# State-space scan followed by an eight-expert mixture with a capacity limit

A Trainium2 kernel in Tile, and a series of changes to it. Each change is traced through the code, then its result is given.

The front takes 16 sequences of 512 tokens two at a time: `project` multiplies them on TensorE into PSUM, `recur` runs the recurrence with `tensor_tensor_scan` on VectorE, and `outputs(q)` stores four statistics and 256 values per token in the DRAM tile `row_d`. Routing gives tokens slots: `inv1` lists the slots of nine pair groups taken from the first half of the tokens, and `inv_g` those of 23 pair groups and seven single groups. The list `order` names the 39 groups, and each step gathers its rows by indirect DMA from the GpSimd queue, normalises and transposes them, applies one expert's weights from one of three `ws` slots, and leads to rows scattered into `out`. The second routing and the capacity mask are generators that `fill()` advances between matmuls according to the estimate in `lead`. Tile derives the semaphores from the reads and writes of the tiles and gives each tile a slot at its first write.

## The inputs

The reference program's inputs, by name, type and shape:

~~~text
L0_attn_u: float32 [16, 512, 256]
L0_attn_log_lambda: float32 [64]
L0_attn_B_w: float32 [64, 256]
L0_attn_C_w: float32 [256, 64]
L0_attn_D: float32 [256]
L0_ffn_waff: float32 [8, 256]
L0_ffn_W1: float32 [8, 256, 1024]
L0_ffn_b1: float32 [8, 1024]
L0_ffn_W2: float32 [8, 1024, 256]
L0_ffn_b2: float32 [8, 256]
L0_ffn_affinity_threshold: float32 []
~~~

## The kernel

This version passes the check below. Parts that the changes do not touch are left out, as marked.

~~~python
from contextlib import ExitStack
import concourse.bass as bass
import concourse.tile as tile
from concourse import mybir
from concourse._compat import with_exitstack
from concourse.masks import make_identity
F32 = mybir.dt.float32
BF16 = mybir.dt.bfloat16
I32 = mybir.dt.int32
AF = mybir.ActivationFunctionType
ALU = mybir.AluOpType
AX = mybir.AxisListType
P = 128
B, S, D = 16, 512, 256
NS = 64
NE = 8
NF = 1024
NC = S // P
NT = B * NC
NTOK = B * S
ND = D // P
NFC = NF // P
HB = B // 2
HT = NT // 2
HTOK = NTOK // 2
PAIR = 2 * P
NP1 = 9
NP2 = (NTOK - NP1 * PAIR) // PAIR
NSING = (NTOK - NP1 * PAIR + NE * (P - 1)) // P - 2 * NP2
NG2 = NP2 + NSING
NHI1 = 2 * NP1
NHI2 = 2 * NP2 + NSING
WROW = ND * NF + NFC * D + NFC
NST = 4
ROW = NST + D
FAR = 16384.0
BIG = 8192.0
LN_EPS = 1e-5
AFF_EPS = 1e-9
MIN_CAPACITY = 4.0
CH = 8
# ... lines 42 to 57 left out
):
    nc = tc.nc
    PSUM = bass.MemoryType.PSUM
    dram = ctx.enter_context(tc.tile_pool(name="dram", bufs=1, space=bass.MemoryType.DRAM))
    row_d = dram.tile([NTOK, ROW], F32, name="row_d")
    st_d = dram.tile([HTOK, NST], F32, name="st_d")
    z_d = dram.tile([NE, D], F32, name="z_d")
    x_rows = x.rearrange("b s d -> (b s) d")
    const = ctx.enter_context(tc.tile_pool(name="const", bufs=1))
    wpool = ctx.enter_context(tc.tile_pool(name="wpool", bufs=3))
    xsp = ctx.enter_context(tc.tile_pool(name="xs", bufs=3))
    hid = ctx.enter_context(tc.tile_pool(name="hid", bufs=2))
    held = ctx.enter_context(tc.tile_pool(name="held", bufs=NP1))
    ps_x = ctx.enter_context(tc.tile_pool(name="ps_x", bufs=1, space=PSUM))
    ps_h = ctx.enter_context(tc.tile_pool(name="ps_h", bufs=2, space=PSUM))
    ps_o = ctx.enter_context(tc.tile_pool(name="ps_o", bufs=1, space=PSUM))
    ps_f = ctx.enter_context(tc.tile_pool(name="ps_f", bufs=1, space=PSUM))
    ps_m = ctx.enter_context(tc.tile_pool(name="ps_m", bufs=1, space=PSUM))
    front_pools = ExitStack()
    fcon = front_pools.enter_context(tc.tile_pool(name="fcon", bufs=1))
    ident = const.tile([P, P], F32, name="ident")
    make_identity(nc, ident)
    ones = const.tile([P, P], F32, name="ones")
    nc.gpsimd.memset(ones, 1.0)
    wcat = fcon.tile([P, ND, NS + NE], F32, name="wcat")
    cw_sb = fcon.tile([P, D], F32, name="cw_sb")
    d_sb = const.tile([P, D], F32, name="d_sb")
    lam = const.tile([P, 1], F32, name="lam")
    thr_sb = const.tile([P, 1], F32, name="thr_sb")
    b1_sb = const.tile([P, NE, NFC], F32, name="b1_sb")
    b2_sb = const.tile([NE, D], F32, name="b2_sb")
# ... lines 89 to 97 left out
    def iota(pattern, name, mult=0, base=0, dt=F32):
        t = const.tile([P] + [n for _, n in pattern], dt, name=name)
        nc.gpsimd.iota(t, pattern, base=base, channel_multiplier=mult, allow_small_or_imprecise_dtypes=True)
        return t
    nc.scalar.activation(lam, lam, AF.Exp, scale=-1.0)
    nc.vector.tensor_scalar_add(lam, lam, 1.0)
    nc.vector.reciprocal(lam, lam)
    ones_s = const.tile([P, S], F32, name="ones_s")
    nc.vector.memset(ones_s, 1.0)
    lam_all = fcon.tile([P, S], F32, name="lam_all")
    nc.vector.tensor_scalar(lam_all, ones_s, lam, None, ALU.mult)
    wide = fcon.tile([P, 2, ND, P], F32, name="wide")
    nc.vector.memset(wide, 0.0)
    wmean = fcon.tile([P, NS + NE], F32, name="wmean")
    wn = const.tile([P, NE], F32, name="wn")
    with tc.tile_pool(name="ps_w", bufs=1, space=PSUM) as ps_w:
        pw = ps_w.tile([P, 2, NS + NE], F32, name="pw")
# ... lines 115 to 121 left out
        wsq = fcon.tile([P, ND, NE], F32, name="wsq")
# ... lines 123 to 125 left out
        wss = const.tile([P, NE], F32, name="wss")
        nc.vector.tensor_copy(wss, pw[:, 1, :NE])
        wr = const.tile([P, NE], F32, name="wr")
# ... lines 129 to 134 left out
    iota_e = iota([[1, NE]], "iota_e", base=-NE)
    iota_g = iota([[1, NP2]], "iota_g")
    iota_lo = iota([[1, P]], "iota_lo", dt=BF16)
    iota_hi = iota([[1, NHI2]], "iota_hi", dt=BF16)
    ones_b = const.tile([P, P], BF16, name="ones_b")
    nc.vector.tensor_copy(ones_b, ones)
    tri = const.tile([P, P], BF16, name="tri")
# ... lines 142 to 144 left out
    vals = const.tile([P, 2, HT, 2], BF16, name="vals")
# ... lines 146 to 148 left out
    v_f = const.tile([P, 1], F32, name="v_f")
# ... lines 150 to 157 left out
    mvr = const.tile([P, B, NC, NST], F32, name="mvr")
    eps4 = const.tile([P, 1], F32, name="eps4")
    nc.vector.memset(eps4, 0.25 * LN_EPS)
    numr = const.tile([P, S], F32, name="numr")
    aff = const.tile([P, 2, NC, HB, NE], F32, name="aff")
    disp = const.tile([P, 2, HT, NE], BF16, name="disp")
    rank = const.tile([P, 2, NE, HT], F32, name="rank")
    base1 = const.tile([P, NE], F32, name="base1")
    lo1 = const.tile([P, NT, P], BF16, name="lo1")
    pt1 = const.tile([P, HT, 2, NHI1], BF16, name="pt1")
    lo = const.tile([P, 2, HT], F32, name="lo")
    n1 = const.tile([P, NE], F32, name="n1")
    p1 = const.tile([P, NE], F32, name="p1")
    inv1 = const.tile([P, NHI1], I32, name="inv1")
    inv_g = const.tile([P, NHI2], I32, name="inv_g")
    inv_s = const.tile([P, NHI2], I32, name="inv_s")
    gei1 = const.tile([P, NP1], I32, name="gei1")
    gei2 = const.tile([P, NG2], I32, name="gei2")
    mslot1 = const.tile([P, NHI1], F32, name="mslot1")
    mslot2 = const.tile([P, NHI2], F32, name="mslot2")
    call = const.tile([P, D], F32, name="call")
    lead = [0.0]
    def pe(work):
        lead[0] += work
    def dve(work):
        lead[0] -= work
    NQ = B // 2
    xts, x4s, burs, hTs, halfs, prss, rows_out = {}, {}, {}, {}, {}, {}, {}
    def load(q, xt2=None, x4=None):
        xts[q] = xt2 or fx.tile([P, 2, ND, S], F32, name="xt2", bufs=2)
        def transposed():
            nc.sync.dma_start(out=xts[q], in_=xt[q].rearrange("p (h dc s) -> p h dc s", h=2, dc=ND))
        if q > 0:
            transposed()
        for h in range(2):
            t = x4[h] if x4 else fx.tile([P, NC, D], F32, name="x4", bufs=4)
            nc.sync.dma_start(out=t, in_=x[2 * q + h].rearrange("(p c) d -> p c d", p=P))
            x4s[q, h] = t
        if q == 0:
            transposed()
    def project(q):
        bur = burs[q] = held.tile([P, S], F32, name="bur", tag="y")
        for h in range(2):
            pb = (ps_f, ps_m)[h].tile([P, S], F32, name="pb", tag="fm"[h])
            pe(1.9)
            m = P if h else NS + NE
            for dc in range(ND):
                nc.tensor.matmul(
                    out=pb[:m, :],
                    lhsT=wide[:, h, dc, :m],
                    rhs=xts[q][:, h, dc, :],
                    start=(dc == 0),
                    stop=(dc == ND - 1),
                )
            rows = slice(h * NS, (h + 1) * NS)
            nrow = (1 - h) * NS
            npart = fin.tile([P, S], F32, name="npart", bufs=2)
            nc.scalar.copy(npart[nrow : nrow + NE, :], pb[nrow : nrow + NE, :])
            k = 2 * q + h
            queue = nc.gpsimd if q < NQ // 2 else nc.scalar
            queue.dma_start(out=numr[k * NE : (k + 1) * NE, :], in_=npart[nrow : nrow + NE, :])
            nc.scalar.copy(bur[rows, :], pb[rows, :])
    def moments(q):
        for h in range(2):
            st = fin.tile([P, NC, 6], F32, name="st", bufs=2)
            for c in range(NC):
                nc.vector.bn_stats(out=st[:, c, :], in_=x4s[q, h][:, c, :])
            for c in range(NC):
                nc.vector.bn_aggr(out=mvr[:, 2 * q + h, c, 0:2], in_=st[:, c, :])
            dve(1.8)
    def roots(q, n=1):
        r0 = fin.tile([P, 2 * n, NC], F32, name=f"r0{n}", bufs=2)
        r2 = fin.tile([P, 2 * n, NC], F32, name=f"r2{n}", bufs=2)
        var = mvr[:, 2 * q : 2 * (q + n), :, 1]
        nc.scalar.activation(r0, var, AF.Sqrt, scale=0.25, bias=eps4)
        nc.scalar.activation(mvr[:, 2 * q : 2 * (q + n), :, 3], var, AF.Sqrt)
        nc.vector.tensor_scalar(r2, var, 0.25, 0.25 * LN_EPS, ALU.mult, ALU.add)
        halfs[q] = r0, r2
    def inverses(q, n=1):
        r0, r2 = halfs[q]
        r1 = fin.tile([P, 2 * n, NC], F32, name=f"r1{n}", bufs=2)
        nc.vector.reciprocal(r1, r0)
        nc.vector.tensor_mul(r1, r1, r2)
        nc.vector.tensor_add(r1, r1, r0)
        nc.vector.reciprocal(mvr[:, 2 * q : 2 * (q + n), :, 2], r1)
        if q < NQ // 2:
            nc.scalar.dma_start(
                out=st_d[2 * q * S : 2 * (q + 1) * S, :].rearrange("(b p c) k -> p b (c k)", b=2, p=P),
                in_=mvr[:, 2 * q : 2 * (q + 1), :, :].rearrange("p b c k -> p b (c k)"),
            )
    def scaled(q):
        prs = ps_f.tile([P, NC, P], F32, name="prs", tag="f")
        pe(1.1)
        for c in range(NC):
            for h in range(2):
                nc.tensor.matmul(
                    out=prs[h * NS : (h + 1) * NS, c, :],
                    lhsT=mvr[:, 2 * q + h, c, 2:3].to_broadcast([P, NS]),
                    rhs=ident,
                    start=True,
                    stop=True,
                )
        prss[q] = prs
    def recur(q):
        dve(2.4)
        bur = burs[q].rearrange("n (p c) -> n c p", c=NC)
        nc.vector.tensor_mul(bur, bur, prss[q])
        hT = hTs[q] = fin.tile([P, S], F32, name="hT", bufs=2)
        nc.vector.tensor_tensor_scan(
            out=hT, data0=lam_all, data1=burs[q], initial=0.0, op0=ALU.mult, op1=ALU.add
        )
    def outputs(q, parts=(0, 1)):
        hTc = hTs[q].rearrange("n (p c) -> n c p", c=NC)
        if 0 in parts:
            rows_out[q] = [fin.tile([P, NC, ROW], F32, name="yrow", bufs=4) for h in range(2)]
            for h in range(2):
                nc.scalar.copy(rows_out[q][h][:, :, 0:NST], mvr[:, 2 * q + h, :, :])
        for c2 in parts:
            pe(1.5)
            py = [ps_y.tile([P, 2, D], F32, name=f"py{h}") for h in range(2)]
            for k in range(2):
                c = 2 * c2 + k
                for h in range(2):
                    rows = slice(h * NS, (h + 1) * NS)
                    nc.tensor.matmul(
                        out=py[h][:, k, :], lhsT=hTc[rows, c, :], rhs=cw_sb[rows, :], start=True, stop=True
                    )
            for h in range(2):
                nc.scalar.copy(rows_out[q][h][:, 2 * c2 : 2 * c2 + 2, NST:], py[h])
        if 1 in parts:
            for h in range(2):
                b = 2 * q + h
                nc.scalar.dma_start(
                    out=row_d[b * S : (b + 1) * S, :].rearrange("(p c) d -> p c d", p=P), in_=rows_out[q][h]
                )
    def urgent():
        return tc.high_priority()
    def small(pool, name, n=NE):
        return pool.tile([P, n], F32, name=name)
    def shifted(pool, name, v, add, bits):
        i = pool.tile([P, NE], I32, name=f"{name}_i")
        r = small(pool, name)
        nc.vector.tensor_scalar(i, v, float(add), None, ALU.add)
        nc.vector.tensor_single_scalar(i, i, bits, ALU.logical_shift_right)
        nc.vector.tensor_copy(r, i)
        return r
    def summed(pool, name, v):
        r = small(pool, name)
        nc.vector.tensor_tensor_scan(
            out=r, data0=ones_s[:, :NE], data1=v, initial=0.0, op0=ALU.mult, op1=ALU.add
        )
        return r
    known = {}
    def ranks(hf, rt, banks, tags):
        shape = [P, NC, HB]
        full = [P, HT, NE]
        def stat(k):
            return mvr[:, hf * HB : (hf + 1) * HB, :, k].rearrange("p b c -> p c b")
        xi = rt.tile(shape, F32, name="xi")
        nc.vector.tensor_scalar_max(xi, stat(3), 1e-30)
        nc.vector.reciprocal(xi, xi)
        nc.vector.tensor_mul(xi, xi, stat(1))
        yield 0.8
        nc.vector.tensor_add(xi, xi, stat(3))
        nc.vector.tensor_mul(xi, xi, stat(2))
        den = rt.tile(full, F32, name="den", tag="den")
# ... lines 324 to 336 left out
            stat(2).unsqueeze(3).to_broadcast([P, NC, HB, NE]),
            ALU.mult,
        )
        yield 0.5
        pn = banks[0].tile([P, NC, HB * NE], F32, name="pn", tag=tags[0])
        rows = slice(hf * HB * NE, (hf + 1) * HB * NE)
        numc = numr.rearrange("k (p c) -> k c p", c=NC)
        for c in range(NC):
            nc.tensor.transpose(pn[:, c, :], numc[rows, c, :], ident[rows, rows])
        yield None
        aff3 = aff[:, hf].rearrange("p c b e -> p (c b) e")
        nc.vector.tensor_tensor(aff3, den, pn.rearrange("p c (b e) -> p (c b) e", e=NE), ALU.mult)
        if hf:
            known["affinities"] = True
        best = rt.tile([P, HT], F32, name="best")
        bneg = rt.tile(full, F32, name="bneg", tag="bneg")
        nc.vector.tensor_reduce(best, aff3, AX.X, ALU.max)
        yield 1.0
        e_neg3 = iota_e.unsqueeze(1).to_broadcast(full)
        nc.vector.tensor_tensor(bneg, aff3, best.unsqueeze(2).to_broadcast(full), ALU.is_equal)
        nc.vector.tensor_mul(bneg, bneg, e_neg3)
        yield 1.0
        nc.vector.tensor_reduce(best, bneg, AX.X, ALU.min)
        nc.vector.tensor_tensor(disp[:, hf], best.unsqueeze(2).to_broadcast(full), e_neg3, ALU.is_equal)
        yield 1.0
        yield None
        by_e = disp[:, hf].rearrange("p t e -> p e t")
        pr = banks[1].tile([P, 2, NE, HT], F32, name="pp", tag=tags[1])
        nc.tensor.matmul(out=pr[:, 1], lhsT=ones_b, rhs=by_e, start=True, stop=True)
        nc.tensor.matmul(out=pr[:, 0], lhsT=tri, rhs=by_e, start=True, stop=True)
        yield None
        run = rt.tile([P, NE, HT], F32, name="run")
# ... lines 369 to 376 left out
        ex = rt.tile([P, NE, HT], F32, name="ex")
# ... lines 378 to 386 left out
    def experts_of(rt, tag, g_e, ge_i, ends):
        for g0, n, end in ends:
            ge = rt.tile([P, n, NE], F32, name=f"ge{tag}{g0}")
            nc.vector.tensor_tensor(
                ge,
                end.unsqueeze(1).to_broadcast([P, n, NE]),
                iota_g[:, :n].unsqueeze(2).to_broadcast([P, n, NE]),
                ALU.is_le,
            )
            nc.vector.tensor_reduce(g_e[:, g0 : g0 + n], ge, AX.X, ALU.add)
        nc.vector.tensor_scalar_min(ge_i, g_e, float(NE - 1))
    def halves(rt, tag, slot, n):
        s_i = rt.tile([P, n], I32, name=f"s_i{tag}")
        hi = rt.tile([P, n], F32, name=f"hi{tag}")
        nc.vector.tensor_copy(s_i, slot)
        nc.vector.tensor_single_scalar(s_i, s_i, 7, ALU.logical_shift_right)
        nc.vector.tensor_copy(hi, s_i)
        return hi
    def low_rows(hf, t0):
        nc.vector.tensor_tensor(
            lo1[:, hf * HT + t0 : hf * HT + t0 + CH, :],
            iota_lo.unsqueeze(1).to_broadcast([P, CH, P]),
            lo[:, hf, t0 : t0 + CH].unsqueeze(2).to_broadcast([P, CH, P]),
            ALU.is_equal,
        )
    def first_routing(rt):
# ... lines 413 to 430 left out
        slot = rt.tile(shape, F32, name="slot1")
        far = rt.tile(shape, F32, name="far1")
# ... lines 433 to 436 left out
        pos = rt.tile([P, HT], F32, name="pos1")
# ... lines 438 to 442 left out
        eq = rt.tile([P, HT, NHI1], BF16, name="eq1")
# ... lines 444 to 453 left out
        pv = ps_o.tile([P, 2, NHI1], F32, name="pv1", tag="po")
# ... lines 455 to 470 left out
    def second_routing(rt, pt2, ps):
# ... lines 472 to 480 left out
        more = small(rt, "more", 1)
        nc.vector.tensor_scalar(more, q_end[:, NE - 1 : NE], -1.0, float(NP2), ALU.mult, ALU.add)
        one = small(rt, "one")
        nc.vector.scalar_tensor_tensor(
# ... lines 485 to 495 left out
        npf = small(rt, "npf")
        nc.vector.tensor_scalar(npf, p_0, -1.0, float(NP2), ALU.mult, ALU.add)
        nc.vector.scalar_tensor_tensor(out=npf, in0=npf, scalar=0.0, in1=np_e, op0=ALU.max, op1=ALU.min)
        rest = small(rt, "rest")
# ... lines 500 to 512 left out
        nc.vector.tensor_sub(jump, s_end, ns_e)
        nc.vector.tensor_scalar(jump, jump, float(P), float(PAIR * NP2), ALU.mult, ALU.add)
        nc.vector.tensor_sub(jump, jump, lim)
        offs = [small(rt, f"off2{hf}") for hf in range(2)]
# ... lines 517 to 521 left out
        g_e = small(rt, "g_e2", NG2)
        experts_of(rt, "b", g_e, gei2, ((0, NP2, p_end), (NP2, NSING, s_end)))
        yield 1.4
        pos = rt.tile([P, 2, HT], F32, name="pos2")
        for hf in range(2):
            shape = [P, NE, HT]
            def over(v):
                return v.unsqueeze(2).to_broadcast(shape)
            slot = rt.tile(shape, F32, name="slot2", tag="den")
            far = rt.tile(shape, F32, name="far2", tag="bneg")
# ... lines 532 to 550 left out
        pv = ps.tile([P, 2, NHI2], F32, name="pv2", tag="m")
        def numbers(t0):
            for t in range(t0, t0 + CH):
                nc.tensor.matmul(
                    out=pv.rearrange("p k h -> p (k h)"),
                    lhsT=lo1[:, t, :],
                    rhs=pt2[:, t].rearrange("p k h -> p (k h)"),
                    start=(t == 0),
                    stop=(t == NT - 1),
                )
        for t0 in range(0, NT, CH):
            ts = slice(t0, t0 + CH)
            eq = rt.tile([P, CH, NHI2], BF16, name="eq2", tag="mp", bufs=2)
# ... lines 564 to 569 left out
            for k in range(2):
                nc.vector.tensor_tensor(
                    pt2[:, ts, k, :], eq, vals2[:, ts, k].unsqueeze(2).to_broadcast([P, CH, NHI2]), ALU.mult
                )
            if t0 > 0:
                numbers(t0 - CH)
            yield 1.7
            if t0 >= HT:
                low_rows(1, t0 - HT)
                yield 1.2
        yield None
        numbers(NT - CH)
        yield None
        token = small(rt, "token2", NHI2)
        none = small(rt, "none", NHI2)
        nc.vector.tensor_scalar(token, pv[:, 1, :], 256.0, None, ALU.mult)
        nc.vector.tensor_tensor(token, token, pv[:, 0, :], ALU.add)
        nc.vector.tensor_scalar(none, pv[:, 1, :], 0.5, FAR, ALU.is_lt, ALU.mult)
        nc.vector.tensor_copy(inv_g, token)
        nc.vector.tensor_tensor(inv_s, token, none, ALU.add)
        known["slots"] = True
        yield 1.0
    def bias_shares(zp):
        gb = zp.tile([P, NE * (NFC * NE + 1)], F32, name="gb")
        nc.vector.memset(gb, 0.0)
        nc.scalar.activation(
            gb.rearrange("p (e k) -> p e k", e=NE)[:, :, : NFC * NE].rearrange("p e (c m) -> p e c m", m=NE)[:, :, :, 0],
            b1_sb,
            AF.Gelu,
        )
        fold = zp.tile([P, NE], F32, name="fold")
        nc.vector.tensor_add(fold, ident[:, 0:NE], ident[:, 32 : 32 + NE])
        nc.vector.tensor_add(fold, fold, ident[:, 64 : 64 + NE])
        crow = zp.tile([P, D], F32, name="crow")
        nc.vector.memset(crow, 0.0)
        pz = ps_f.tile([P, 2, D], F32, name="pz", tag="f")
        w2 = {}
        def load_w2(i):
            e, c = divmod(4 * i, NFC)
            w2[i] = zp.tile([P, 4, D], F32, name="w2s", bufs=2)
            k = ND * NF + c * D
            nc.sync.dma_start(
                out=w2[i], in_=w[e * P : (e + 1) * P, k : k + 4 * D].rearrange("p (c d) -> p c d", c=4)
            )
        def products(i):
            for c in range(4):
                m = 4 * i + c
                j = m % 3
                e = m // NFC
                nc.tensor.matmul(
                    out=pz[32 * j : 32 * j + NE, 0, :],
                    lhsT=gb[:, m * NE + 0 : (m + 1) * NE],
                    rhs=w2[i][:, c, :],
                    start=(m < 3),
                    stop=(m >= NE * NFC - 3),
                )
        def shares():
            for j in range(3):
                nc.scalar.copy(crow[32 * j : 32 * j + NE, :], pz[32 * j : 32 * j + NE, 0, :])
            pca = ps_f.tile([P, 2, D], F32, name="pca", tag="f")
            nc.tensor.matmul(out=pca[:, 0, :], lhsT=ones, rhs=crow, start=True, stop=False)
            nc.tensor.matmul(out=pca[:, 0, :], lhsT=ones[:NE, :], rhs=b2_sb, start=False, stop=True)
            nc.tensor.matmul(out=pca[:NE, 1, :], lhsT=fold, rhs=crow, start=True, stop=True)
            nc.scalar.copy(call, pca[:, 0, :])
            z8 = zp.tile([NE, D], F32, name="z8")
            nc.scalar.copy(z8, pca[:NE, 1, :])
            nc.scalar.dma_start(out=z_d, in_=z8)
        return load_w2, products, shares
    def behind(transfer, event):
        if event is not None:
            tc.add_manual_dep(
                transfer.ins,
                event.ins.name,
                mybir.DependencyInfo(mybir.DependencyClass.Sync, mybir.DependencyReason.DATA),
                reason="begun where the queues have room",
            )
    def gather(t, src, idx, event=None):
        begun = nc.gpsimd.indirect_dma_start(
            out=t, out_offset=None, in_=src, in_offset=bass.IndirectOffsetOnAxis(ap=idx, axis=0)
        )
        behind(begun, event)
    def expert(g, gei):
        return nc.sync.value_load(gei[0:1, g : g + 1], min_val=0, max_val=NE - 1)
    def weights(e, event=None):
        ws = wpool.tile([P, WROW], F32, name="ws", tag="ws")
        behind(nc.sync.dma_start(out=ws, in_=w[bass.ds(e * P, P), :]), event)
        return ws
    def bias_row(e):
        zb = fp.tile([P, D], F32, name="zb", bufs=3)
        nc.sync.dma_start(out=zb, in_=z_d[bass.ds(e, 1), :].to_broadcast([P, D]))
        return zb
    def turned(xn, n, px_pool):
        px = px_pool.tile([P, ND, PAIR], F32, name="px", tag="px")
        for dc in range(ND):
            for s in range(n):
                nc.tensor.transpose(px[:, dc, s * P : (s + 1) * P], xn[:, s, dc * P : (dc + 1) * P], ident)
        xsT = hid.tile([P, ND, PAIR], F32, name="xsT")
        pe(0.35 * n)
        dve(0.1 + 0.3 * n)
        return xsT, nc.vector.tensor_copy(xsT[:, :, : n * P], px[:, :, : n * P])
    def hidden(ws, xsT, n, po_pool, between):
# ... lines 671 to 674 left out
        hs = hid.tile([P, NFC, PAIR], F32, name="hs", tag="hs")
        for c2 in range(NFC // 2):
            ph = ps_h.tile([P, 2, PAIR], F32, name="ph", tag="ph")
# ... lines 678 to 693 left out
        po = po_pool.tile([P, 2, D], F32, name="po", tag="po")
# ... lines 695 to 707 left out
    def rows_of(src_x, src_row, inv, k0, n, events, stats_only=False):
        if stats_only:
            xs = xsp.tile([P, 2, D], F32, name="xs")
            yr = xsp.tile([P, 2, NST], F32, name="st")
        else:
            xs = fp.tile([P, 2, D], F32, name="sums", bufs=7)
            yr = fp.tile([P, 2, ROW], F32, name="yr", bufs=4)
        def get(what):
            for s in range(n):
                k = slice(k0 + s, k0 + s + 1)
                event = events[what] if s == 0 else None
                if what == 0:
                    gather(xs[:, s, :], src_x, inv[:, k], event)
                elif stats_only:
                    gather(yr[:, s, :], st_d, inv[:, k], event)
                else:
                    gather(yr[:, s, :], src_row, inv[:, k], event)
        return xs, yr, get
    def normal(xs, st, n):
        xn = xsp.tile([P, 2, D], F32, name="xn", bufs=2)
        dve(0.45 * n)
        for s in range(n):
            event = nc.vector.tensor_scalar(
                xn[:, s, :], xs[:, s, :], st[:, s, 0:1], st[:, s, 2:3], ALU.subtract, ALU.mult
            )
        return xn, event
    def rests(xs, yr, xn, n):
        v = fp.tile([P, 2, D], F32, name="v", tag="v")
        dve(0.2 + 1.2 * n)
        def over(t):
            return t.unsqueeze(1).to_broadcast([P, n, D])
        r = xs[:, :n, :]
        nc.vector.tensor_add(r, r, yr[:, :n, NST:])
        nc.vector.tensor_tensor(v[:, :n, :], xn[:, :n, :], over(d_sb), ALU.mult)
        nc.vector.tensor_add(r, r, v[:, :n, :])
        nc.vector.tensor_tensor(r, r, over(call), ALU.add)
    def finish(zb, y, r, inv, mslot, k0, n):
        v = fp.tile([P, 2, D], F32, name="w", tag="v")
# ... lines 746 to 749 left out
        for s in range(n):
            nc.vector.scalar_tensor_tensor(
                out=r[:, s, :], in0=v[:, s, :], scalar=mslot[:, k0 + s : k0 + s + 1], in1=r[:, s, :],
                op0=ALU.mult, op1=ALU.add,
            )
            put = nc.gpsimd.indirect_dma_start(
                out=out,
                out_offset=bass.IndirectOffsetOnAxis(ap=inv[:, k0 + s : k0 + s + 1], axis=0),
                in_=r[:, s, :],
                in_offset=None,
                bounds_check=NTOK - 1,
                oob_is_err=False,
            )
            tc.declare_no_dep(put.ins, group="rows", reason="a token has one slot, and so one writer")
            tc.add_to_no_dep_group("rows", put.ins)
    def capacity(mk):
        while "affinities" not in known:
            yield None
        affc = mk.tile([P, NC, P], F32, name="affc", tag="affc")
        nc.vector.tensor_copy(
            affc.rearrange("p c (h k) -> p h c k", h=2), aff.rearrange("p h c b e -> p h c (b e)")
        )
        yield 0.8
        cap = small(mk, "cap", 1)
        col = small(mk, "col", 1)
        nc.vector.tensor_reduce(col, aff.rearrange("p h c b e -> p (h c b e)"), AX.X, ALU.add)
        yield 0.8
        yield None
        pa = ps_f.tile([P, S], F32, name="pa", tag="f")
        for c in range(NC):
            nc.tensor.transpose(pa[:, c * P : (c + 1) * P], affc[:, c, :], ident)
        row = known["row"] = mk.tile([P, S], F32, name="row")
        nc.vector.tensor_copy(row.rearrange("k (p c) -> k c p", c=NC), pa.rearrange("k (c p) -> k c p", c=NC))
        yield 0.8
        yield None
        pm = ps_f.tile([P, 1], F32, name="pm", tag="f")
        nc.tensor.matmul(out=pm, lhsT=ones, rhs=col, start=True, stop=True)
        yield None
        nc.vector.tensor_scalar(cap, pm, 1.0 / (NT * P * NE), thr_sb, ALU.mult, ALU.subtract)
        nc.scalar.activation(cap, cap, AF.Exp, scale=-1.0)
        yield 0.2
        yield None
        yield None
        nc.vector.tensor_scalar_add(cap, cap, 1.0)
        nc.vector.reciprocal(cap, cap)
        nc.vector.tensor_scalar_mul(cap, cap, float(S))
        cap_i = mk.tile([P, 1], I32, name="cap_i")
        nc.vector.tensor_copy(cap_i, cap)
        yield 0.8
        cap_r = small(mk, "cap_r", 1)
        nc.vector.tensor_copy(cap_r, cap_i)
        above = small(mk, "above", 1)
        nc.vector.tensor_tensor(above, cap_r, cap, ALU.is_gt)
        nc.vector.tensor_sub(cap, cap_r, above)
        nc.vector.tensor_scalar(cap, cap, MIN_CAPACITY, float(S), ALU.max, ALU.min)
        known["capacity"] = cap
        yield 0.8
    def capacity_mask(mk, pt2):
        while "capacity" not in known:
            yield None
        row, cap = known["row"], known["capacity"]
        junk = mk.tile([P, S], F32, name="junk")
        cnt = mk.tile([P, 1], F32, name="cnt")
        plus = mk.tile([P, 1], F32, name="plus")
        sgn = mk.tile([P, 1], F32, name="sgn")
        kth = mk.tile([P, 1], F32, name="kth")
        tmp1 = mk.tile([P, 1], F32, name="tmp1")
        nc.vector.tensor_scalar(junk, row, 0.0, None, ALU.is_ge, ALU.add, accum_out=cnt)
        nc.vector.tensor_tensor(plus, cnt, cap, ALU.is_ge)
        yield 1.0
        nc.vector.tensor_scalar(sgn, plus, 2.0, -1.0, ALU.mult, ALU.add)
        nc.vector.tensor_scalar(tmp1, cap, 2.0, -float(S + 1), ALU.mult, ALU.add)
        nc.vector.tensor_mul(tmp1, tmp1, plus)
        nc.vector.tensor_sub(kth, tmp1, cap)
        nc.vector.tensor_scalar_add(kth, kth, float(S + 1))
        yield 1.0
        srow = mk.tile([P, S], F32, name="srow", tag="srow")
        nc.vector.tensor_scalar(srow, row, sgn, None, ALU.mult)
        found = mk.tile([P, 1], I32, name="found")
        cand = mk.tile([P, 1], I32, name="cand")
        take = mk.tile([P, 1], I32, name="take")
# ... lines 831 to 840 left out
        least = mk.tile([P, 1], F32, name="least")
        nc.vector.tensor_mul(least, found.bitcast(F32), sgn)
        sel = mk.tile([P, S], F32, name="sel")
        nc.vector.tensor_scalar(sel, row, least, None, ALU.is_gt, ALU.add, accum_out=cnt)
        nc.vector.tensor_sub(tmp1, cap, cnt)
        yield 1.2
        tie = mk.tile([P, S], F32, name="tie", tag="affc")
        nc.vector.tensor_scalar(tie, row, least, None, ALU.is_equal)
        yield 0.5
        nc.vector.tensor_tensor_scan(
            out=junk, data0=ones_s, data1=tie, initial=0.0, op0=ALU.mult, op1=ALU.add
        )
        yield 1.3
        nc.vector.scalar_tensor_tensor(
            out=junk, in0=junk, scalar=tmp1, in1=tie, op0=ALU.is_le, op1=ALU.mult
        )
        yield 0.8
        nc.vector.tensor_add(sel, sel, junk)
        yield 0.8
        yield None
        while "slots" not in known:
            yield None
        ps_s = ps_m.tile([P, S], F32, name="ps_s", tag="m")
        selc = sel.rearrange("k (p c) -> k c p", c=NC)
        for c in range(NC):
            nc.tensor.transpose(ps_s[:, c * P : (c + 1) * P], selc[:, c, :], ident)
        yield None
        own = mk.tile([P, 2, NC, HB * NE], F32, name="own", tag="srow")
        nc.vector.tensor_tensor(
            own,
            disp.rearrange("p h (c b) e -> p h c (b e)", c=NC),
            ps_s.rearrange("p (c h k) -> p h c k", c=NC, h=2),
            ALU.mult,
        )
        yield 1.2
        mtok = mk.tile([P, NT], F32, name="mtok")
        nc.vector.tensor_reduce(mtok, own.rearrange("p h c (b e) -> p (h c b) e", e=NE), AX.X, ALU.add)
        yield 0.8
        for tag, pt, nt, nhi, mslot in (("1", pt1, HT, NHI1, mslot1), ("2", pt2, NT, NHI2, mslot2)):
            pk = ps_m.tile([P, nhi], F32, name=f"pk{tag}", tag="m")
            def held_back(t0, mp):
                for t in range(t0, t0 + CH):
                    nc.tensor.matmul(
                        out=pk, lhsT=lo1[:, t, :], rhs=mp[:, t - t0, :], start=(t == 0), stop=(t == nt - 1)
                    )
            mps = {}
            for t0 in range(0, nt, CH):
                ts = slice(t0, t0 + CH)
                mp = mps[t0] = mk.tile([P, CH, nhi], BF16, name="mp", tag="mp", bufs=2)
# ... lines 890 to 892 left out
                if t0 > 0:
                    held_back(t0 - CH, mps[t0 - CH])
                yield 0.2 + 0.01 * nhi
            yield None
            held_back(nt - CH, mps[nt - CH])
            yield None
            nc.vector.tensor_single_scalar(mslot, pk, 0.0, ALU.is_gt)
            yield 0.2
    PE, DVE, ACT, POOL, SP = (e.engine for e in (nc.tensor, nc.vector, nc.scalar, nc.gpsimd, nc.sync))
    HQ = NQ // 2
    order = list(range(NP1))
    for g in range(NP2):
        order.append(NP1 + g)
        if g % 3 == 1 and g // 3 < NSING - 1:
            order.append(NP1 + NP2 + g // 3)
    order.append(NP1 + NP2 + NSING - 1)
    steps = NP1 + NG2
    assert len(order) == steps
    AHEAD = 3
    EARLY = 4
    wss, rows, xns, xsTs, zbs, held_y = {}, {}, {}, {}, {}, {}
    events = {}
    def span(i):
        g = order[i] - NP1
        return (2 * i, 2) if g < 0 else (2 * g, 2) if g < NP2 else (NP2 + g, 1)
    def gathered(i, what, event):
        if i >= steps:
            return
        if what == 0:
            two = [None, None]
            if i < NP1:
                rows[i] = (*rows_of(x_rows, row_d[:HTOK, :], inv1, *span(i), two, stats_only=True), two)
            else:
                rows[i] = (*rows_of(x_rows, row_d, inv_g, *span(i), two), two)
        rows[i][3][what] = event
        rows[i][2](what)
    def normed(i):
        if i < steps:
            with urgent():
                xns[i], events[i, "xn"] = normal(*rows[i][:2], span(i)[1])
    def summed_up(i):
        if NP1 <= i < steps:
            rests(*rows[i][:2], xns[i], span(i)[1])
    def turn(i, pool):
        if i < steps:
            with urgent():
                xsTs[i], events[i, "xsT"] = turned(xns[i], span(i)[1], pool)
    def fetched(i, event=None):
        if i < NP1:
            wss[i] = weights(expert(i, gei1), event)
        elif i < steps:
            wss[i] = weights(expert(order[i] - NP1, gei2), event)
    def keep(i, po):
        held_y[i] = held.tile([P, 2, D], F32, name="y", tag="y")
        nc.scalar.copy(held_y[i], po)
    dealt = []
    def fill():
        waiting = []
        while lead[0] > 0 and len(waiting) < len(dealt):
            for work in dealt:
                if work not in waiting:
                    break
            done = next(work, "end")
            if done == "end":
                dealt.remove(work)
            elif done is None:
                waiting.append(work)
            else:
                dve(done)
        lead[0] = min(lead[0], 0.0)
    def drained():
        while dealt:
            lead[0] = 1.0
            fill()
    front_x = ExitStack()
    with front_pools:
        fin = front_pools.enter_context(tc.tile_pool(name="fin", bufs=2))
        ps_y = front_pools.enter_context(tc.tile_pool(name="ps_y", bufs=1, space=PSUM))
        with tc.manual_schedule(engines={PE, DVE, ACT, POOL, SP}):
            fx = front_x.enter_context(tc.tile_pool(name="fx", bufs=2, side="right"))
            rt1 = front_x.enter_context(tc.tile_pool(name="rt1", bufs=1, side="right"))
            for q in range(HQ + 2):
                load(q)
            x_late = wpool.tile([P, WROW], F32, name="x_late", tag="ws")
            late = [
                dict(
                    xt2=hid.tile([P, 2, ND, S], F32, name="xt_late", tag="hs"),
# ... lines 980 to 985 left out
            ]
            load(HQ + 2, **late[0])
            for q in range(HQ):
                project(q)
                moments(q)
                roots(q)
                if q > 0:
                    scaled(q - 1)
                    recur(q - 1)
                inverses(q)
                if q > 1:
                    outputs(q - 2)
            routing = first_routing(rt1)
            for meanwhile in (
                lambda: outputs(HQ - 2),
                lambda: None,
                lambda: (project(HQ), project(HQ + 1)),
            ):
                while next(routing) is not None:
                    pass
                meanwhile()
            for _ in routing:
                pass
            fetched(0)
            load(HQ + 3, **late[1])
            gathered(0, 0, None)
            gathered(0, 1, None)
            scaled(HQ - 1)
            recur(HQ - 1)
            outputs(HQ - 1)
            moments(HQ)
            roots(HQ)
            project(HQ + 2)
            inverses(HQ)
            scaled(HQ)
            normed(0)
            turn(0, ps_x)
            fetched(1, events[0, "xn"])
            gathered(1, 0, events[0, "xn"])
            gathered(1, 1, events[0, "xsT"])
            recur(HQ)
            moments(HQ + 1)
            normed(1)
            lead[0] = 0.0
            for i in range(EARLY):
                def between(stage, event):
                    if i == 0 and stage in (1, 3):
                        gathered(2, stage // 2, event)
                    if stage in ((4, 5) if i == 0 else (1, 3)):
                        gathered(i + AHEAD, int(stage in (3, 5)), event)
                    if stage == (3 if i == 0 else 1):
                        turn(i + 1, ps_x)
                    if stage == 0 and i > 0:
                        scaled(HQ + i)
                        recur(HQ + i)
                    if stage in (2, 3):
                        outputs(HQ + i, (stage - 2,))
                    if i == 0 and stage == 5:
                        project(HQ + 3)
                po = hidden(wss[i], xsTs[i], 2, ps_o, between)
                fetched(i + 2)
                keep(i, po)
                if i == 0:
                    moments(HQ + 2)
                    moments(HQ + 3)
                    normed(2)
                    roots(HQ + 1, 3)
                    inverses(HQ + 1, 3)
                    front_x.close()
                    mk = ctx.enter_context(tc.tile_pool(name="mk", bufs=1, side="right", reuse_waits="tile"))
                    pt2 = mk.tile([P, NT, 2, NHI2], BF16, name="pt2")
                    dealt += [capacity(mk), second_routing(mk, pt2, ps_m), capacity_mask(mk, pt2)]
                else:
                    normed(i + 2)
    with (
        tc.tile_pool(name="fp", bufs=2, reuse_waits="tile") as fp,
        tc.tile_pool(name="ps_x2", bufs=1, space=PSUM) as ps_x2,
        tc.tile_pool(name="ps_o2", bufs=1, space=PSUM) as ps_o2,
    ):
        pieces = NE * NFC // 4
        NW = 4
        held_rows = {}
        with tc.manual_schedule(engines={PE, DVE, POOL, SP}):
            load_w2, products, shares = bias_shares(mk)
            load_w2(0)
            load_w2(1)
            for i in range(EARLY, steps):
                j, turn_of = divmod(i - NP1 - 1, 3)
                if not 0 <= j < NP1:
                    turn_of = None
                if i == NP1:
                    drained()
                if i >= NP1:
                    zbs[i] = bias_row(expert(order[i] - NP1, gei2))
                if turn_of == 2:
                    zb1 = bias_row(expert(j, gei1))
# ... lines 1082 to 1084 left out
                def between(stage, event):
# ... lines 1086 to 1088 left out
                    if stage == 3:
                        gathered(i + AHEAD, 1, event)
                    if stage == 3 + n and turn_of in (0, 1):
                        if turn_of == 0:
                            held_rows[j] = rows_of(x_rows, row_d, inv1, 2 * j, 2, [event, None])
                        held_rows[j][2](turn_of)
                    k = {0: 0, 2: 1, 4: 2, 5: 3}.get(stage, NW) + NW * (i - EARLY)
                    if stage in (0, 2, 4, 5) and k < pieces:
                        products(k)
                        pe(1.1)
# ... lines 1099 to 1120 left out
def kernel(**inputs):
# ... lines 1122 to 1124 left out
    def flat(name):
        return _np.asarray(inputs[name])
# ... lines 1127 to 1145 left out
    for name, a in given.items():
        a = _np.ascontiguousarray(a)
        arrays[f"in_{name}_dram"] = a
        args.append(
            nc.dram_tensor(f"in_{name}_dram", a.shape, mybir.dt.from_np(a.dtype), kind="ExternalInput").ap()
        )
    out = nc.dram_tensor("out_0_dram", (NTOK, D), F32, kind="ExternalOutput").ap()
# ... lines 1153 to 1157 left out
~~~

## The check

Each version is built for the chip and then run in the instruction-level simulator with its race detector on. The run must end, and the outputs must be finite and agree with the reference within bounds. A version can fail by a data race (a PSUM bank conflict among them), a semaphore race, a deadlock, NaN or inf, wrong values, a read of memory that it has not written, or a refusal by the build. The simulator fills memory that was never written with NaN and refuses most reads of bytes that still belong to an earlier tile. Tile gives a tile its slot at its first write; tiles of one tag take their slots in the order in which the code first writes them, while other ready work may be reordered; a deadlock over slots is found when the kernel is built.

## Change 1, to the kernel above

~~~diff
--- before.py
+++ after.py
@@ -903,9 +903,8 @@
     order = list(range(NP1))
     for g in range(NP2):
         order.append(NP1 + g)
-        if g % 3 == 1 and g // 3 < NSING - 1:
+        if g % 3 == 1 and g // 3 < NSING:
             order.append(NP1 + NP2 + g // 3)
-    order.append(NP1 + NP2 + NSING - 1)
     steps = NP1 + NG2
     assert len(order) == steps
     AHEAD = 3
~~~

The change places every single group, the last one included, after a pair group inside the loop over `NP2`, so `order` now ends on a pair group instead of a single one. Two things are to be checked: whether `order` holds each of the `NP1 + NG2` groups exactly once, and whether the slots of `sums`, `yr` and `ws` are released in the order in which the reordered steps claim them.

`NP2` is 23 and `NSING` is 7, so `NG2` is 30 and `steps` is 39. Pair groups append 9 to 31. The condition `g // 3 < NSING` holds with `g % 3 == 1` at `g` = 1, 4, 7, 10, 13, 16 and 19, which append 32 to 38; `g` = 22 fails, because 22 // 3 is 7. With the nine entries of `range(NP1)` the list has 39 entries, each group once.

Step 34 is pair 19 in both lists, so only steps 35 to 38 differ: the last single group now comes before pairs 20, 21 and 22. `gathered` calls `rows_of` once per step and `fetched` calls `weights` once per step. From step 9 on their tiles are `[P, 2, D]`, `[P, 2, ROW]` and `[P, WROW]`, whatever `n` is, and `rows`, `xns` and `wss` are keyed by the step.

The claims and reads of the steps therefore follow the step number. The held rows take the same `sums` and `yr` slots at steps that `divmod(i - NP1 - 1, 3)` fixes; at step 35 their second gather moves from stage 5 to stage 4, still after the one for step 38 at stage 3, so the 7, 4 and 3 slots go round in the same sequence. A single group gathers only `s` = 0, and `normal`, `turned` and `rests` touch only the first `n` tiles, so no unwritten half is read.

Verdict: it passes the check.

Result: the version passed the check.

## Change 2, on top of change 1

~~~diff
--- before.py
+++ after.py
@@ -1011,14 +1011,13 @@
             gathered(0, 1, None)
             scaled(HQ - 1)
             recur(HQ - 1)
-            outputs(HQ - 1)
             moments(HQ)
             roots(HQ)
             project(HQ + 2)
             inverses(HQ)
-            scaled(HQ)
             normed(0)
             turn(0, ps_x)
+            scaled(HQ)
             fetched(1, events[0, "xn"])
             gathered(1, 0, events[0, "xn"])
             gathered(1, 1, events[0, "xsT"])
~~~

The change drops the call `outputs(HQ - 1)` and moves `scaled(HQ)` from before `normed(0)` to after `turn(0, ps_x)`. Two things are to be checked: whether `prs` of `scaled(HQ)` is still written before `recur(HQ)` reads it and takes its `ps_f` slot in a workable order, and whether every row of `row_d` that a gather reads is written by some remaining `outputs` call.

`prs` takes tag "f" of `ps_f`, which has one slot. Around the move the claims of that tag are `prs` of `scaled(HQ - 1)`, `pb` of `project(HQ + 2)`, then `prs` of `scaled(HQ)`. `normed(0)` writes `xn` in `xsp`, and `turn(0, ps_x)` writes `px` in `ps_x`, so the claims keep their sequence. `inverses(HQ)` still precedes the call and `recur(HQ)` still follows it. This place holds.

`NQ` is 8 and `HQ` is 4. `outputs(q)` holds the printed store to `row_d`, 1024 rows for sequences `2 * q` and `2 * q + 1`. The remaining calls are 0 and 1 in the loop, 2 from `outputs(HQ - 2)`, and 4 to 7 from `outputs(HQ + i, (stage - 2,))`. Number 3 is gone, so rows 3072 to 4095 are never written.

The first nine steps gather statistics from `st_d` and miss nothing. Later steps gather `row_d` through `inv_g`, and `held_rows` gathers it through `inv1`. Every token has a slot in one of the two, so these gathers fetch the missing rows into `yr`, and the simulator's fill for unwritten memory is NaN.

Verdict: it produces NaN or inf.

Result: the version produced NaN or inf.

~~~text
NonfiniteError: row_d_57 has 8580 nan elements, 25.78125% of the runs that the gather moves
~~~

## Change 3, to the kernel above

This one passes the check and is taken as given; later changes start from it.

~~~diff
--- before.py
+++ after.py
@@ -597,10 +597,10 @@
             b1_sb,
             AF.Gelu,
         )
-        fold = zp.tile([P, NE], F32, name="fold")
+        fold = zp.tile([P, NE], F32, name="fold", bufs=1)
         nc.vector.tensor_add(fold, ident[:, 0:NE], ident[:, 32 : 32 + NE])
         nc.vector.tensor_add(fold, fold, ident[:, 64 : 64 + NE])
-        crow = zp.tile([P, D], F32, name="crow")
+        crow = zp.tile([P, D], F32, name="crow", bufs=1)
         nc.vector.memset(crow, 0.0)
         pz = ps_f.tile([P, 2, D], F32, name="pz", tag="f")
         w2 = {}
@@ -631,7 +631,7 @@
             nc.tensor.matmul(out=pca[:, 0, :], lhsT=ones[:NE, :], rhs=b2_sb, start=False, stop=True)
             nc.tensor.matmul(out=pca[:NE, 1, :], lhsT=fold, rhs=crow, start=True, stop=True)
             nc.scalar.copy(call, pca[:, 0, :])
-            z8 = zp.tile([NE, D], F32, name="z8")
+            z8 = zp.tile([NE, D], F32, name="z8", bufs=1)
             nc.scalar.copy(z8, pca[:NE, 1, :])
             nc.scalar.dma_start(out=z_d, in_=z8)
         return load_w2, products, shares
~~~

## Change 4, on top of change 3

~~~diff
--- before.py
+++ after.py
@@ -903,9 +903,8 @@
     order = list(range(NP1))
     for g in range(NP2):
         order.append(NP1 + g)
-        if g % 3 == 1 and g // 3 < NSING - 1:
+        if g % 3 == 1 and g // 3 < NSING:
             order.append(NP1 + NP2 + g // 3)
-    order.append(NP1 + NP2 + NSING - 1)
     steps = NP1 + NG2
     assert len(order) == steps
     AHEAD = 3
~~~

The change lets the loop that builds `order` insert all `NSING` single groups and removes the final append, so the last step handles two tiles of rows rather than one. Two things are to be checked: whether the loop reaches enough values of `g` to satisfy `assert len(order) == steps`, and whether `between` still issues each gather and held-row turn before its consumer at the shifted steps.

`NP2` is 23, so `g` runs from 0 to 22. The seventh value with `g % 3 == 1` is 19, and 19 // 3 is 6, below `NSING` = 7. The list gets 9 + 23 + 7 = 39 entries, and `steps` is `NP1 + NG2` = 9 + 30 = 39, so the assertion holds.

The two lists agree up to step 34. At `stage == 3`, `between` calls `gathered(i + AHEAD, 1, event)` with `AHEAD` 3, so the second gathers of steps 35 to 38 are issued in steps 32 to 35, and calls for step 39 and beyond return. `span` sizes each by its own step: column 52 for step 35, then columns 40 to 45 for steps 36 to 38. `normed(i)` and `summed_up(i)` use the same `span(i)`.

By `divmod(i - NP1 - 1, 3)`, held group 8 has turns 0, 1 and 2 at steps 34, 35 and 36. Step 35 now has one tile, so `stage == 3 + n` selects stage 4; single groups at steps 11 and 23 already take turn 1 there. The second gather of `held_rows[8]` is still requested one step before turn 2, and no held turn falls on steps 37 and 38. Stage 4 still follows stage 3, so the `yr` slots go to step 38 and then to held group 8, as before.

Verdict: it passes the check.

Result: the version passed the check.
